# A change to a kernel

A Trainium2 kernel in raw Bass. Each change is traced through the code before it is run; then its result is given, and at the end why.

## The inputs

From the reference program:

~~~python
kernel_name = 'mk_conv_seq_d4_conv_nhwc768_r4_a6371a'
~~~

The reference program's inputs, by name, type and shape:

~~~text
x: float32 [4, 16, 16, 192]
L0_conv_norm1_g: float32 [192]
L0_conv_norm1_b: float32 [192]
L0_conv_qkv_w: float32 [192, 576]
L0_conv_qkv_b: float32 [576]
L0_conv_proj_w: float32 [192, 192]
L0_conv_proj_b: float32 [192]
L0_conv_rel_pos_h: float32 [27, 16]
L0_conv_rel_pos_w: float32 [27, 16]
L0_conv_norm2_g: float32 [192]
L0_conv_norm2_b: float32 [192]
L0_conv_mlp_w1: float32 [192, 768]
L0_conv_mlp_b1: float32 [768]
L0_conv_mlp_w2: float32 [768, 192]
L0_conv_mlp_b2: float32 [192]
L1_conv_wq: float32 [192, 576]
L1_conv_bq: float32 [576]
L1_conv_wk: float32 [192, 576]
L1_conv_bk: float32 [576]
L1_conv_wv: float32 [192, 576]
L1_conv_bv: float32 [576]
L1_conv_rel_pos_0: float32 [31, 48]
L1_conv_rel_pos_1: float32 [31, 48]
L1_conv_wo: float32 [576, 192]
L1_conv_bo: float32 [192]
L1_conv_ln1_scale: float32 [192]
L1_conv_ln1_offset: float32 [192]
L1_conv_ln2_scale: float32 [192]
L1_conv_ln2_offset: float32 [192]
L1_conv_w1: float32 [192, 768]
L1_conv_b1: float32 [768]
L1_conv_w2: float32 [768, 192]
L1_conv_b2: float32 [192]
L2_conv_g1: float32 [192]
L2_conv_beta1: float32 [192]
L2_conv_w_qkv: float32 [192, 576]
L2_conv_b_qkv: float32 [576]
L2_conv_w_proj: float32 [192, 192]
L2_conv_b_proj: float32 [192]
L2_conv_rel_pos_h: float32 [27, 16]
L2_conv_rel_pos_w: float32 [27, 16]
L2_conv_g2: float32 [192]
L2_conv_beta2: float32 [192]
L2_conv_w_fc1: float32 [192, 768]
L2_conv_b_fc1: float32 [768]
L2_conv_w_fc2: float32 [768, 192]
L2_conv_b_fc2: float32 [192]
L3_conv_w1: float32 [2, 8, 24, 24]
L3_conv_b1: float32 [2, 8, 24]
L3_conv_w2: float32 [2, 8, 24, 24]
L3_conv_b2: float32 [2, 8, 24]
~~~

## The kernel

This version passes the check below. Parts that the changes do not touch are left out, as marked.

~~~python
from contextlib import ExitStack
import numpy as np
import concourse.bass as bass
from concourse import mybir
F32 = mybir.dt.float32
F32R = mybir.dt.float32r
ALU = mybir.AluOpType
ACT = mybir.ActivationFunctionType
AX = mybir.AxisListType
NB, IMG, C = 4, 16, 192
TOK = IMG * IMG
NT = NB * TOK
TILES = NT // 128
CK = C // 2
HEADS, HALF = 12, 6
FF = 4 * C
FM = FF // 128
BIG = 2.0 ** 100
EDGE = 14
INNER = EDGE * EDGE
HALF_IN = INNER // 2
RIGHT = IMG * (IMG - EDGE)
BORDER = IMG * IMG - INNER
EDGES = 2 * BORDER
FIRST_EDGE = NB * INNER
PAD_KEYS = INNER - (IMG - EDGE) ** 2
FIRST_PAD = FIRST_EDGE + EDGES
PROBS = 2 * FIRST_EDGE + 2 * EDGES + 4 * EDGES
WINDOWS = 6
FREQ = IMG // 2 + 1
MODES = IMG * FREQ
MT = MODES // 2
NBLK, BS = 8, C // 8
SHRINK = 0.01
class Layer:
    def __init__(self, index, head_dim, window, eps, gelu):
        self.index, self.hd, self.win, self.eps, self.gelu = index, head_dim, window, eps, gelu
        self.pads = IMG % window != 0
        self.dim = HEADS * head_dim
        self.scale = head_dim ** -0.5
        self.per_chunk = CK // head_dim
        self.chunks = HEADS // self.per_chunk
        self.slot = 32 if head_dim == 16 else 64
        self.vcol = 32 if head_dim == 16 else 49
        self.per_group = 128 // self.slot
        self.groups = HEADS // self.per_group
        self.rel = 2 * window - 1
        self.npad = PAD_KEYS if self.pads else 0
        self.keys = NT + self.npad
        self.pc = self.npad // 2
        self.vtiles = 2 * NB + 2 if self.pads else TILES
        self.tiles = 1 if head_dim == 16 else 2
        self.ring = 6 if head_dim == 16 else 4
        parts = 2 if self.tiles == 1 else 1
        self.rel_row = 3 * head_dim if self.tiles == 1 else head_dim
        self.mask_row = self.rel_row + 2 * parts * window
        self.max_row = self.mask_row + (WINDOWS + 2 if self.pads else 0)
        self.rows = self.max_row + 2
# ... lines 59 to 62 left out
        self.pv_heads = 4 if self.pads else 2
        self.pv_steps = 5 if self.pads else 4
        self.max_units = 6 if self.pads else 4
# ... lines 66 to 69 left out
LAYERS = [Layer(0, 16, 14, 1e-5, ACT.Gelu), Layer(1, 48, 16, 1e-5, ACT.Gelu_apprx_tanh),
          Layer(2, 16, 14, 1e-6, ACT.Gelu)]
def border():
    right = [(y, x, 0 if y < EDGE else 2) for y in range(IMG) for x in range(EDGE, IMG)]
    return right + [(y, x, 1) for y in range(EDGE, IMG) for x in range(EDGE)]
def key_constants(L):
# ... lines 76 to 79 left out
    ones = np.ones((2, n), np.float32)
    def place(j, kh, kw):
        hot[w - 1 - kh, :, 0, j] = 1
        hot[w - 1 - kw, :, 1, j] = 1
# ... lines 84 to 108 left out
def query_masks():
    m = np.zeros((WINDOWS + 2, NT), np.float32)
    for b in range(NB):
        for i, (_, _, window) in enumerate(border()):
            j = edge_queries(b // 2).start + b % 2 * BORDER + i
            m[:WINDOWS, j] = -BIG
            m[b % 2 * 3 + window, j] = 0
            m[WINDOWS, j] = -BIG if window == 0 else 0
            m[WINDOWS + 1, j] = -BIG if window == 1 else 0
    return m
def edge_queries(k):
    return slice(FIRST_EDGE + k * EDGES, FIRST_EDGE + (k + 1) * EDGES)
def edge_keys(k):
    at = FIRST_EDGE + k * (EDGES + PAD_KEYS)
    return slice(at, at + EDGES)
def inner_keys(b, part=None):
    if part is None:
        return slice(b * INNER, (b + 1) * INNER)
    return slice(b * INNER + part * HALF_IN, b * INNER + (part + 1) * HALF_IN)
def pad_keys_of(pc):
    half = PAD_KEYS // 2
    return slice(FIRST_PAD + pc * half, FIRST_PAD + (pc + 1) * half)
def fourier():
    pos = np.arange(IMG)
    h, w, kh, kw = np.meshgrid(pos, pos, pos, np.arange(FREQ), indexing="ij")
    ang = 2 * np.pi * ((h * kh + w * kw) % IMG) / IMG
    cos, sin = np.cos(ang).reshape(TOK, MODES) / IMG, np.sin(ang).reshape(TOK, MODES) / IMG
    weight = np.tile(np.where((np.arange(FREQ) == 0) | (np.arange(FREQ) == FREQ - 1), 1.0, 2.0), IMG)
    fwd = np.concatenate([cos, -sin], 1)
    inv = np.stack([(cos * weight).T, (-sin * weight).T])
    fwd = fwd.reshape(2, 128, 2 * MODES).transpose(1, 0, 2)
    inv = inv.reshape(2, 2, MT, TOK).transpose(2, 1, 0, 3)
    return np.ascontiguousarray(fwd, np.float32), np.ascontiguousarray(inv, np.float32)
class Count:
    def __init__(self, nc, ctx, name, per_layer, step=1):
        self.sem = ctx.enter_context(nc.semaphore(name))
        self.base = [sum(per_layer[:i]) for i in range(len(per_layer) + 1)]
        self.step = step
    def at(self, layer, i):
        return self.sem, self.step * (self.base[layer] + i + 1)
SLOTS = max(L.ring for L in LAYERS)
MAX_BANK, TR_BANK, O_BANK = (0, 1), 5, (6, 7)
def alternate(main, extra):
    taken = 0
    for i, step in enumerate(main):
        yield step, False
        while taken * len(main) < (i + 1) * len(extra):
            yield extra[taken], True
            taken += 1
def spread(main, extra):
    return [step for step, _ in alternate(main, extra)] if main else extra
def chunk_units(c):
    return [(kind, c, u) for kind in ("q", "k", "rh", "rw") for u in range(2)]
def first_chunk(L, heads):
    early = [("q", 0, 0)] if L.pads else [("q", 0, 0), ("k", 0, 0)]
    out = [(*unit, 4 + k) for k, unit in enumerate(early)]
    out.append(("turn", 0, 1, 2))
    for k, unit in enumerate(u for u in chunk_units(0) if u not in early):
        out.append((*unit, k % 4))
        if L.pads and unit == ("q", 0, 1):
            out.append(("split", 0, 0, 0))
    out += [("aug", h, 0, 0) for h in range(heads)]
    return out + [("v", t, 0, 4 + 2 * (t % 2)) for t in range(L.vtiles)]
def windowed_attention(L):
    out = first_chunk(L, L.ring)
    later = chunk_units(1)
    out += [(*unit, 2 + k % 2) for k, unit in enumerate(later[:4])]
    ahead = 2
    out += [("max", 0, k, 0) for k in range(L.max_units)]
    out += [("max", 1, k, 0) for k in range(2)] + [("maxT", 0, 0, 0)]
    out += [("max", 1, k, 0) for k in range(2, L.max_units)]
    main, late = [], []
    for h in range(HEADS):
        first = h - L.pv_heads
        values = [("pv", first, k, 0) for k in range(L.pv_steps)] if h and h % L.pv_heads == 0 else []
        for k in range(L.units):
            main.append((("scores", h, k, 0), 2 * INNER if k < NB else 2 * EDGES if k == NB else 4 * EDGES))
            if h == 0 and k in (3, 5) or h == 1 and k in (1, 3):
                if (h, k) == (0, 3):
                    main.append((("split", 1, 0, 0), 0))
                main.append(((*later[4 + 2 * h + k // 4 if h == 0 else 6 + k // 2], TR_BANK), 1024))
            if h == 2 and k == 0:
                main += [(("aug", m, 0, 0), 0) for m in (L.ring, L.ring + 1)]
            if h >= 2 and k == L.units - 1 and h + L.ring < HEADS:
                main.append((("aug", h + L.ring, 0, 0), 0))
            if k < len(values):
                main.append((values[k], 8 * INNER if k < NB else 24 * EDGES))
            main += [(step, 0) for at, step in late if at == k]
        late = []
        if values and h % L.per_group == 0:
            g = h // L.per_group - 1
            main += [(("copy_o", g, 0, 0), 0), (("sums", g, 0, 0), 0)]
            late = [(3, ("inverse", g, 0, 0)), (5, ("divide", g, 0, 0))]
    maxima = [("max", m, k, 0) for m in range(ahead, HEADS) for k in range(L.max_units)]
    end = sum(wide for step, wide in main[:main.index((("scores", HEADS - 2, 0, 0), 2 * INNER))])
    spent, taken, turned = 0, 0, 1
    for step, wide in main:
        out.append(step)
        spent += wide
        least = step[1] * L.units + step[2] + 10 - ahead * L.max_units if step[0] == "scores" else 0
        while taken < len(maxima) and (taken * end < spent * len(maxima) or taken < least):
            out.append(maxima[taken])
            taken += 1
            if turned < ahead + (taken - 2) // L.max_units:
                out.append(("maxT", turned, 0, 0))
                turned += 1
        if taken == len(maxima) and turned < HEADS and step[0] == "scores":
            out.append(("maxT", turned, 0, 0))
            turned += 1
        if step == ("scores", HEADS - 2, 1, 0):
            out.append(("weights", 0, 0, 0))
    g = L.groups - 1
    out += [("pv", HEADS - L.pv_heads, k, 0) for k in range(L.pv_steps)]
    return out + [("copy_o", g, 0, 0), ("sums", g, 0, 0), ("inverse", g, 0, 0), ("divide", g, 0, 0)]
def whole_attention(L):
    out = []
    upfront = L.tiles
    out += first_chunk(L, L.per_chunk)
    units = [unit for c in range(1, L.chunks) for unit in chunk_units(c)]
    beside = [(*unit, 2 + k % 2) for k, unit in enumerate(units[:4 * L.tiles])]
    units = units[4 * L.tiles:]
    out += beside[:2 * L.tiles]
    out += [("max", 0, k, 0) for k in range(4)] + [("max", 1, 0, 0), ("maxT", 0, 0, 0)]
    out += [("max", 1, k, 0) for k in range(1, 4)] + [beside[2 * L.tiles], ("maxT", 1, 0, 0)]
    out += beside[2 * L.tiles + 1:]
    if L.tiles == 2:
        out += [("aug", h, 0, 0) for h in range(L.per_chunk, 2 * L.per_chunk)]
    waiting = list(range(upfront * L.per_chunk, HEADS))
    ready, scored = upfront * L.per_chunk, 0
    def lay_out_heads():
        while waiting and waiting[0] < ready and waiting[0] - L.ring < scored:
            out.append(("aug", waiting.pop(0), 0, 0))
    finished = []
    for h in range(0, HEADS, 2):
        main = [("scores", a, k, 0) for a in (h, h + 1) for k in range(L.units)]
        main += [("pv", h, k, 0) for k in range(NB)]
        maxima = []
        if h + 2 < HEADS:
            maxima = [("max", a, k, 0) for a in (h + 2, h + 3) for k in range(4)] + [("maxT", h + 3, 0, 0)]
            maxima.insert(5, ("maxT", h + 2, 0, 0))
        mine, units = units[:L.per_pair], units[L.per_pair:]
        extra = [(*unit, L.unit_banks[k % len(L.unit_banks)]) for k, unit in enumerate(mine)]
        first = L.tiles - 1 if h else 4
        fill = extra[:first] + spread(maxima[:6], extra[first:]) + maxima[6:]
        for k, part in enumerate(finished):
            fill.insert(min(1 + 3 * k, len(fill)), part)
        for step, filled in alternate(main, fill):
            if not filled:
                out.append(step)
                if step[0] == "scores" and step[2] == L.units - 1:
                    scored = step[1] + 1
                    lay_out_heads()
            else:
                out.append(step)
                if step[0] == "rw" and step[2] == 1:
                    ready = (step[1] + 1) * L.per_chunk
                    lay_out_heads()
        if (h + 2) % L.per_group == 0:
            g = h // L.per_group
            out.append(("copy_o", g, 0, 0))
            out.append(("sums", g, 0, 0))
            finished = [("inverse", g, 0, 0), ("divide", g, 0, 0)]
        else:
            finished = []
        if h == HEADS - 2:
            out.append(("weights", 0, 0, 0))
    out += finished
    assert not units and not waiting
    return out
def attention_steps(L):
    n = L.index
    out = []
    if n == 0:
        out += [("ln", 0, 0, 0), ("turn", 0, 0, 0), ("ln", 0, 1, 0)]
    out += windowed_attention(L) if L.pads else whole_attention(L)
    out += [("proj", t, 0, t) for t in range(TILES)]
    out += [("proj", t, 1, t) for t in range(4)] + [("ln", 1, 0, 0)]
    out += [("proj", t, 1, t) for t in range(4, TILES)] + [("turn", 1, 0, 0), ("ln", 1, 1, 0)]
    out += [("up", m, 0, 4 + m) for m in range(2)] + [("turn", 1, 1, 2)]
    out += [("gelu", m, 0, 4 + m) for m in range(2)]
    out += [(step, m, 0, (m + 2) % 4) for m in range(2, FM) for step in ("up", "gelu")]
    out += [("down", t, 0, 4 + t % 4) for t in range(4)]
    out += [(step, m, 1, m % 4) for m in range(FM) for step in ("up", "gelu")]
    down = [("down", t, 0, 4 + t % 4) for t in range(4, TILES)]
    if n + 1 < len(LAYERS):
        out += [("next_ln", 0, 0, 0), *down[:3], ("next_turn", 0, 0, 0), down[3], ("next_ln", 0, 1, 0)]
# ... lines 295 to 297 left out
def all_steps():
    for L in LAYERS:
        for step, i, u, bank in attention_steps(L):
            if step in ("next_ln", "next_turn"):
                yield LAYERS[L.index + 1], step[5:], i, u, bank
            else:
                yield L, step, i, u, bank
def build(nc, io, out):
    with ExitStack() as ctx:
        _build(nc, ctx, io, out)
def _build(nc, ctx, io, out):
    def sb(where, name, shape, dt=F32):
        return where.enter_context(nc.sbuf_tensor(name, shape, dt))
    def count(name, per_layer, step=1):
        return Count(nc, ctx, name, per_layer, step)
    X = sb(ctx, "X", [128, TILES, C])
    XNOS = sb(ctx, "XNOS", [128, TILES * C])
    XN = XNOS[:, :].rearrange("p (t c) -> p t c", t=TILES)
    OS = XNOS[:, 0:NT].rearrange("p (k t) -> p k t", k=2)
    XT = sb(ctx, "XT", [CK, 2, NT])
    IDN = sb(ctx, "IDN", [128, 128])
    STAT = sb(ctx, "STAT", [128, TILES, 6])
    MV = sb(ctx, "MV", [128, TILES, 2])
    STD = sb(ctx, "STD", [128, TILES])
    RSTD = sb(ctx, "RSTD", [128, TILES])
    EPS = sb(ctx, "EPS", [128, 2])
    WQKV = sb(ctx, "WQKV", [CK, 2, 3 * max(L.dim for L in LAYERS)])
    COL = [sb(ctx, f"COL{L.index}", [128, 8 + 2 * L.chunks + FM]) for L in LAYERS]
    SKB = [sb(ctx, f"SKB{L.index}", [CK, L.chunks]) for L in LAYERS]
    VB = [sb(ctx, f"VB{L.index}", [128, L.dim]) for L in LAYERS]
    B2 = [sb(ctx, f"B2_{L.index}", [128, C]) for L in LAYERS]
    RB = [sb(ctx, f"RB{L.index}", [CK, 2, L.rel, L.per_chunk]) for L in LAYERS]
    PS = ctx.enter_context(nc.psum_tensor("PS", [128, 8, 512], F32))
    mem = []
    for L in LAYERS:
# ... lines 333 to 336 left out
        attn = ExitStack()
        rw = L.per_chunk * L.win
        m["OT"] = sb(attn, f"OT{n}", [128, L.groups, NT])
        m["REL"] = sb(attn, f"REL{n}", [rw, 2, 2, NT] if L.tiles == 1 else [2 * rw, 2, NT], F32R)
        m["QHL"] = sb(attn, f"QHL{n}", [CK, 3 if L.pads else 2, NT], F32R)
        m["KHL"] = sb(attn, f"KHL{n}", [CK, 3 if L.pads else 2, L.keys], F32R)
        m["QA"] = sb(attn, f"QA{n}", [max(L.depth), L.tiles, L.ring, NT], F32R)
        m["KA"] = sb(attn, f"KA{n}", [max(L.depth), L.tiles, L.ring, L.keys], F32R)
        if L.pads:
            m["q"] = XNOS[0:CK, 0:NT]
            m["k"] = m["OT"][0:CK, :, :].rearrange("p g t -> p (g t)")[:, 0:L.keys]
            m["PT"] = sb(attn, f"PT{n}", [EDGES, 4, PROBS])
            m["XP"] = m["PT"][0:CK, 2:4, 0:NT]
            m["KC"], m["QM"] = m["PT"][0:L.rows - L.rel_row, 0, 0:L.keys], m["PT"][0:WINDOWS + 2, 1, 0:NT]
            m["BV"] = sb(attn, f"BV{n}", [L.pc, HEADS, L.slot])
        else:
            m["q"] = sb(attn, f"QD{n}", [CK, NT])[:, :]
            m["k"] = sb(attn, f"KD{n}", [CK, NT])[:, :]
            m["PT"] = sb(attn, f"PT{n}", [128, 2, 2, NT])
            m["KC"] = sb(attn, f"KC{n}", [L.rows - L.rel_row, TOK])[:, :]
        m["NM"] = sb(attn, f"NM{n}", [L.max_rows, 2, L.max_cols // 2])
        m["HL"] = sb(attn, f"HL{n}", [L.max_rows, 2, L.max_cols], F32R)
        m["NR"] = sb(attn, f"NR{n}", [L.max_cols, 2, L.max_rows], F32R)
        m["V"] = sb(attn, f"V{n}", [128, L.vtiles, HEADS * L.vcol + L.slot - L.vcol])
        m["SUMS"] = sb(attn, f"SUMS{n}", [128, 2, L.per_group * NT // 128])
# ... lines 362 to 368 left out
    spectral.enter_context(nc.sbuf_tensor("under_mlp", [128, 11000], F32))
    FW = sb(spectral, "FW", [128, 2, 2 * MODES])
    GI = sb(spectral, "GI", [MT, 2, 2, TOK])
    WS = sb(spectral, "WS", [CK, 2, 2, 2, CK])
# ... lines 373 to 376 left out
    XF = sb(spectral, "XF", [CK, 2, 2, NB * MODES])
    O1 = sb(spectral, "O1", [CK, 2, 2, NB * MODES])
    O2 = sb(spectral, "O2", [MT, 2, NB, 2, 2, CK])
    SH = sb(spectral, "SH", [MT, 2, 2, 2 * C])
    Y = sb(spectral, "Y", [128, TILES, C])
    spectral.close()
    def per(f):
        return [f(L) for L in LAYERS] + [0]
    dve_step = ctx.enter_context(nc.semaphore("dve_step"))
# ... lines 386 to 417 left out
    max_psum = count("max_psum", per(lambda L: HEADS * L.max_units))
    max_done = count("max_done", per(lambda L: HEADS * L.max_units))
    max_hi, max_lo = count("max_hi", [HEADS] * 3 + [0]), count("max_lo", [HEADS] * 3 + [0])
    maxT_psum = count("maxT_psum", [HEADS] * 3 + [0])
    maxT_done = count("maxT_done", [HEADS] * 3 + [0])
    max_row_in = [count(f"max_row_in{p}", per(lambda L: HALF * L.max_dmas), 16)
                  for p in (0, 1)]
    scores_psum = count("scores_psum", per(lambda L: HEADS * L.units))
    probs_done = count("probs_done", per(lambda L: HEADS * L.units))
    pv_done = count("pv_done", per(lambda L: HEADS // L.pv_heads * L.pv_steps))
    o_copied = count("o_copied", per(lambda L: 2 * L.groups))
    one_group = per(lambda L: L.groups)
    sums_in, inv_stored, inv_in = (count(x, one_group, 16) for x in ("sums_in", "inv_stored", "inv_in"))
    sums_inv = count("sums_inv", one_group)
    o_done = count("o_done", per(lambda L: 2 * L.groups))
    proj_psum = count("proj_psum", [TILES] * 3 + [0])
    x_mid = count("x_mid", [TILES] * 3 + [0])
    x_biased = count("x_biased", [2] * 3 + [0])
    up_psum = count("up_psum", [2 * FM] * 3 + [0])
    gelu_done = count("gelu_done", [2 * FM] * 3 + [0])
    down_psum = count("down_psum", [TILES] * 3 + [0])
    x_end = count("x_end", [TILES] * 3 + [0])
    w_prep = count("w_prep", [0, 0, 0, 3])
    fwd_psum, fwd_done = count("fwd_psum", [0, 0, 0, 8]), count("fwd_done", [0, 0, 0, 4])
# ... lines 442 to 448 left out
    def aug_at(L, h):
        return aug_in[h % L.ring].at(L.index, (h // L.ring + 1) * L.aug_dmas - 1)
    def max_row_at(L, h):
        return max_row_in[h % 2].at(L.index, (h // 2 + 1) * L.max_dmas - 1)
    def chunk_read(L, c):
        return [aug_at(L, h) for h in range(c * L.per_chunk, (c + 1) * L.per_chunk)]
    def inverses(L, g):
        return io["inverses"][g * L.per_group:(g + 1) * L.per_group, :]
    def values(L, t, h):
        return mem[L.index]["V"][0:v_rows(L, t), t, h * L.vcol:h * L.vcol + L.slot]
    def image(ap):
        return ap.rearrange("r (b y x) -> r b y x", b=NB, y=IMG)
    def by_window(ap, b=NB):
        first = b * INNER
        edges = ap[:, first:first + b * BORDER].rearrange("r (b e) -> r b e", b=b)
        return (ap[:, 0:first].rearrange("r (b y x) -> r b y x", b=b, y=EDGE),
                edges[:, :, 0:RIGHT].rearrange("r b (y x) -> r b y x", y=IMG),
                edges[:, :, RIGHT:].rearrange("r b (y x) -> r b y x", x=EDGE))
    def by_place(ap):
        return ap[:, :, 0:EDGE, 0:EDGE], ap[:, :, :, EDGE:], ap[:, :, EDGE:, 0:EDGE]
    def rel_views(L, m, step, u, bank, low):
        axis, rows = int(step == "rw"), L.per_chunk * L.win
# ... lines 471 to 483 left out
        src = PS[0:rows, bank, :].rearrange("r (x b y) -> r b y x", b=NB, x=8)
# ... lines 485 to 488 left out
    def v_rows(L, t):
        return 128 if not L.pads else HALF_IN if t < 2 * NB else EDGES
    def raw(ap):
        return ap.bitcast(F32) if ap.dtype == F32R else ap
    block = ctx.enter_context(nc.Block())
    @block.sync
    def _(sp):
# ... lines 496 to 498 left out
        for dst, src in ((IDN[:, :], io["idn"]), (EPS[:, :], io["eps"]), (COL[0][:, :], io["col0"])):
            sp.dma_start(dst, src).then_inc(first_in.sem, 16)
        def load_wqkv(n):
            sp.dma_start(WQKV[:, :, 0:3 * LAYERS[n].dim], io[f"wqkv{n}"]).then_inc(wqkv_in.sem, 16)
# ... lines 503 to 519 left out
        def load_proj(n):
            sp.dma_start(mem[n]["WP"][:, :, :], io[f"wp{n}"]).then_inc(wp_in.sem, 16)
        load_wqkv(0)
        for L in LAYERS:
# ... lines 524 to 530 left out
        for L, step, h, u, bank in all_steps():
# ... lines 532 to 575 left out
            elif step == "weights":
                for wait in chunk_read(L, L.chunks - 1):
                    sp.wait_ge(*wait)
                sp.dma_start(m["W1"][:, :, :], io[f"w1_{n}"]).then_inc(mlp_in.sem, 16)
                sp.dma_start(m["W2"][:, :, :], io[f"w2_{n}"]).then_inc(mlp_in.sem, 16)
            elif step == "sums":
                sp.wait_ge(*o_copied.at(n, 2 * h + 1))
                if h:
                    sp.wait_ge(*sums_inv.at(n, h - 1))
                sp.dma_start(m["SUMS"][:, 0, :], OS[L.hd::L.slot, :, :]).then_inc(sums_in.sem, 16)
            elif step == "inverse":
                sp.wait_ge(*sums_inv.at(n, h))
                sp.dma_start(inverses(L, h).rearrange("g (p c) -> (g p) c", p=L.slot), m["SUMS"][:, 1, :])\
                    .then_inc(inv_stored.sem, 16)
            elif step == "divide":
                if h == 0 and L.pads:
                    sp.wait_ge(*k_lo.at(n, L.chunks - 1))
                sp.wait_ge(*inv_stored.at(n, h))
                sp.dma_start(m["OT"][:, h, :], inverses(L, h).unsqueeze(1).broadcast_to([L.per_group, L.slot, NT]))\
                    .then_inc(inv_in.sem, 16)
            elif step == "proj" and h == 0 and u == 0:
# ... lines 597 to 616 left out
        sp.wait_ge(*y_out.at(3, 1))
    @block.gpsimd
    def _(pool):
        def prepare(L):
            n, m = L.index, mem[L.index]
            if n:
                pool.wait_ge(*x_mid.at(n - 1, TILES - 1))
            nc.gpsimd.memset(m["HL"][:, :, :].bitcast(F32), 0.0).then_inc(hl_zero.sem, 1)
            v = m["V"][:, :, 0:HEADS * L.vcol].rearrange("p t (h d) -> p t h d", h=HEADS)
            for t in range(L.vtiles):
                if L.vcol > L.hd + 1:
                    nc.gpsimd.memset(v[:, t, :, L.hd + 1:], 0.0)
                if L.slot > L.vcol:
                    nc.gpsimd.memset(m["V"][:, t, HEADS * L.vcol:], 0.0)
                ins = nc.gpsimd.memset(v[:, t, :, L.hd:L.hd + 1], 1.0)
            ins.then_inc(v_ones.sem, 1)
            if L.pads:
                pool.wait_ge(*const_in.at(0, 10))
                nc.gpsimd.memset(m["BV"][:, :, L.hd + 1:], 0.0)
                nc.gpsimd.memset(m["BV"][:, :, L.hd:L.hd + 1], 1.0)
                nc.gpsimd.tensor_copy(m["BV"][:, :, 0:L.hd],
                                      VB[n][0:L.pc, :].rearrange("p (h d) -> p h d", h=HEADS))\
                    .then_inc(pad_values.sem, 1)
        prepare(LAYERS[0])
        for L, step, i, u, bank in all_steps():
            n, m = L.index, mem[L.index]
            if step in ("q", "k") and u == 1 and not (L.pads and step == "q"):
# ... lines 644 to 649 left out
                if L.pads:
                    pool.wait_ge(*pad_keys.at(n, i))
                nc.gpsimd.tensor_copy(part[:, 0, :], m[step]).then_inc(hi_done.sem, 1)
                pool.wait_ge(*hi_done.at(n, i))
                if L.pads:
# ... lines 655 to 657 left out
            elif step == "turn" and i == 0 and L.pads:
                pool.wait_ge(*xt_done.at(n, 2 * u + 1))
                for k in range(2):
                    for dst, src in zip(by_window(m["XP"][:, k, :]), by_place(image(XT[:, k, :]))):
                        ins = nc.gpsimd.tensor_copy(dst[:, 2 * u:2 * u + 2], src[:, 2 * u:2 * u + 2])
                ins.then_inc(xp_done.sem, 1)
            elif step == "divide":
                pool.wait_ge(*inv_in.at(n, i))
                for k in range(2):
                    o = m["OT"][:, i, k * 512:(k + 1) * 512]
                    nc.gpsimd.tensor_tensor(o, OS[:, k, :], o, ALU.mult).then_inc(o_done.sem, 1)
            elif step == "ln" and i == 1:
                pool.wait_ge(*xn_done.at(n, TILES + 4 * u + 3))
                for t in range(4 * u, 4 * u + 4):
                    ins = nc.gpsimd.tensor_tensor(X[:, t, :], X[:, t, :], B2[n][:, :], ALU.add)
                ins.then_inc(x_biased.sem, 1)
            elif step == "down" and i == 0 and n + 1 < len(LAYERS):
                prepare(LAYERS[n + 1])
        pool.wait_ge(*spectral_in.at(3, 4))
        nc.gpsimd.tensor_scalar(W1N[:, :, :], WS[:, 0, :, 1, :], -1.0, None, ALU.mult).then_inc(w_prep.sem, 1)
        nc.gpsimd.tensor_copy(W2S[:, :, 0, :, :], WS[:, 1, :, :, :])
        nc.gpsimd.tensor_copy(W2S[:, :, 1, 1, :], WS[:, 1, :, 0, :]).then_inc(w_prep.sem, 1)
        nc.gpsimd.tensor_scalar(W2S[:, :, 1, 0, :], WS[:, 1, :, 1, :], -1.0, None, ALU.mult).then_inc(w_prep.sem, 1)
        for u in range(8):
            pool.wait_ge(*s2_biased.at(3, u))
# ... lines 683 to 687 left out
    def _(act):
        act.wait_ge(*first_in.at(0, 2))
        for L, step, i, u, bank in all_steps():
# ... lines 691 to 697 left out
            elif step == "turn":
                s = i
                g = COL[n][0:CK, 4 * s:4 * s + 4]
                for k in range(2):
                    act.wait_ge(*xt_psum.at(n, 4 * s + 2 * u + k))
                    nc.scalar.activation(XT[:, k, u * 512:(u + 1) * 512], PS[0:CK, bank + k, :], ACT.Identity,
                                         scale=g[:, k:k + 1], bias=g[:, 2 + k:3 + k]).then_inc(xt_done.sem, 1)
            elif step in ("q", "k"):
                if i and u == 0:
# ... lines 707 to 713 left out
                else:
# ... lines 715 to 721 left out
                    for dst, src in pieces:
                        ins = nc.scalar.activation(dst, src, ACT.Identity, bias=SKB[n][:, i:i + 1], scale=L.scale)
                    ins.then_inc(k_done.sem, 1)
            elif step in ("rh", "rw"):
                act.wait_ge(*psum_of[step].at(n, 2 * i + u))
# ... lines 727 to 729 left out
                for dst, src in rel_views(L, m, step, u, bank, 0):
                    ins = nc.scalar.activation(dst, src, ACT.Copy)
                ins.then_inc((rh_hi_done if step == "rh" else rw_hi_done).sem, 1)
            elif step == "scores":
                h, k = i, u
                j = L.units * h + k
                bank = L.score_banks[j % len(L.score_banks)]
                if L.pads:
                    if h >= 4:
                        act.wait_ge(*pv_done.at(n, L.pv_steps * ((h - 4) // L.pv_heads) + min(k, 4)))
                    size, at, wide = ((HALF_IN, 2 * k * INNER, 2 * INNER) if k < 4 else
                                      (EDGES, 2 * FIRST_EDGE, 2 * EDGES) if k == 4 else
                                      (L.pc, 2 * FIRST_EDGE + 2 * EDGES, 4 * EDGES))
                    dst, src = m["PT"][0:size, h % 4, at:at + wide], PS[0:size, bank, 0:wide]
                else:
                    if h >= 2:
                        act.wait_ge(*pv_done.at(n, L.pv_steps * (h // 2 - 1) + 2 * (k // 2) + 1))
                    dst, src = m["PT"][:, h % 2, k % 2, (k // 2) * 512:(k // 2 + 1) * 512], PS[:, bank, :]
                act.wait_ge(*scores_psum.at(n, j))
                nc.scalar.activation(dst, src, ACT.Exp).then_inc(probs_done.sem, 1)
            elif step == "copy_o":
                act.wait_ge(*pv_done.at(n, (i + 1) * L.per_group // L.pv_heads * L.pv_steps - 1))
                if i:
                    act.wait_ge(*o_done.at(n, 2 * i - 1))
                elif L.pads:
                    act.wait_ge(*q_lo.at(n, L.chunks - 1))
                for k in range(2):
# ... lines 757 to 760 left out
                    for dst, src in pieces:
                        ins = nc.scalar.activation(dst, src, ACT.Copy)
                    ins.then_inc(o_copied.sem, 1)
            elif step == "gelu":
                j = FM * u + i
                act.wait_ge(*up_psum.at(n, j))
                b1 = 8 + 2 * L.chunks + i
                nc.scalar.activation(m["HT"][:, i, u * 512:(u + 1) * 512], PS[:, bank, :], L.gelu,
                                     bias=COL[n][:, b1:b1 + 1]).then_inc(gelu_done.sem, 1)
        act.wait_ge(*spectral_in.at(3, 4))
        for u in range(0, 8, 2):
# ... lines 772 to 776 left out
        for u in range(8):
            cc, r, half = u // 4, u // 2 % 2, u % 2
            act.wait_ge(*s1_psum.at(3, u))
            nc.scalar.activation(O1[:, cc, r, half * 2 * MODES:(half + 1) * 2 * MODES], PS[0:CK, u, 0:2 * MODES],
                                 ACT.Relu, bias=SB1[:, cc, r:r + 1]).then_inc(s1_done.sem, 1)
    @block.vector
    def _(dve):
        steps = [0]
        def link(ins):
            steps[0] += 1
            ins.then_inc(dve_step, 1)
            dve.wait_ge(dve_step, steps[0])
        dve.wait_ge(*first_in.at(0, 2))
        for L, step, i, u, bank in all_steps():
            n, m = L.index, mem[L.index]
            if step == "ln":
# ... lines 793 to 795 left out
                for t in tiles:
                    if s == 1:
                        dve.wait_ge(*x_mid.at(n, t))
                    elif n:
                        dve.wait_ge(*x_end.at(n - 1, t))
                    ins = nc.vector.bn_stats(STAT[:, t, :], X[:, t, :])
                link(ins)
                for t in tiles:
                    ins = nc.vector.bn_aggr(MV[:, t, :], STAT[:, t, :])
                ins.then_inc(mean_var.sem, 1)
                dve.wait_ge(*mean_var.at(n, 2 * s + u))
                dve.wait_ge(*std_done.at(n, 2 * s + u))
                link(nc.vector.reciprocal(RSTD[:, 4 * u:4 * u + 4], STD[:, 4 * u:4 * u + 4]))
                if s == 1 and u == 0:
                    dve.wait_ge(*o_done.at(n, 2 * L.groups - 1))
                if 2 * n + s:
                    last = 4 * s + 2 * u + 1 - 4
                    dve.wait_ge(*(xt_psum.at(n, last) if s else xt_psum.at(n - 1, last + 8)))
                for t in tiles:
                    nc.vector.tensor_scalar(XN[:, t, :], X[:, t, :], MV[:, t, 0:1], RSTD[:, t:t + 1],
                                            ALU.subtract, ALU.mult).then_inc(xn_done.sem, 1)
            elif step == "v":
                t = i
                if t == 0:
                    dve.wait_ge(*v_ones.at(n, 0))
                    dve.wait_ge(*const_in.at(0, 10))
                dve.wait_ge(*v_psum.at(n, t))
                nh, rows = HEADS if L.hd == 16 else HEADS // 2, v_rows(L, t)
                v = m["V"][0:rows, t, 0:HEADS * L.vcol].rearrange("p (h d) -> p h d", h=HEADS)
                for g in range(HEADS // nh):
                    ins = nc.vector.tensor_tensor(
                        v[:, g * nh:(g + 1) * nh, 0:L.hd],
                        PS[0:rows, bank + g, 0:nh * L.hd].rearrange("p (h d) -> p h d", h=nh),
                        VB[n][0:rows, g * nh * L.hd:(g + 1) * nh * L.hd].rearrange("p (h d) -> p h d", h=nh), ALU.add)
                ins.then_inc(v_done.sem, 1)
            elif step == "q" and i == 0 and u == 0:
                if n:
                    dve.wait_ge(*const_in.at(0, 10))
                nc.vector.tensor_scalar(SKB[n][:, :], COL[n][0:CK, 8 + L.chunks:8 + 2 * L.chunks], L.scale,
                                        None, ALU.mult).then_inc(skb_done.sem, 1)
            elif step == "split":
                if i:
                    for wait in chunk_read(L, i - 1):
# ... lines 839 to 842 left out
                for k in range(3):
                    ins = nc.vector.tensor_copy(hi[k], src[k])
                ins.then_inc(q_hi.sem, 1)
                dve.wait_ge(*q_hi.at(n, i))
                nc.vector.tensor_copy(m["QHL"][:, 2, :], m["QHL"][:, 0, :].bitcast(F32))
                for k in range(3):
                    ins = nc.vector.tensor_tensor(lo[k], src[k], hi[k].bitcast(F32), ALU.subtract)
                ins.then_inc(q_lo.sem, 1)
            elif step == "k" and u == 0 and L.pads:
                if i:
                    dve.wait_ge(*k_lo.at(n, i - 1))
                nc.vector.tensor_scalar(m["k"][:, FIRST_PAD:FIRST_PAD + PAD_KEYS],
                                        COL[n][0:CK, 8 + L.chunks + i:9 + L.chunks + i].broadcast_to([CK, PAD_KEYS]),
                                        L.scale, None, ALU.mult).then_inc(pad_keys.sem, 1)
            elif step in ("rh", "rw"):
                hi_done, done = (rh_hi_done, rh_done) if step == "rh" else (rw_hi_done, rw_done)
                dve.wait_ge(*hi_done.at(n, 2 * i + u))
                for (lo, src), (hi, _) in zip(rel_views(L, m, step, u, bank, 1), rel_views(L, m, step, u, bank, 0)):
                    ins = nc.vector.tensor_tensor(lo, src, hi.bitcast(F32), ALU.subtract)
                ins.then_inc(done.sem, 1)
            elif step == "max":
                h, p, j = i, i % 2, L.max_units * i + u
# ... lines 865 to 871 left out
                else:
                    dst, src = nm[0:EDGES, 4 + u:5 + u], PS[0:EDGES, bank, 0:EDGES + PAD_KEYS]
                nc.vector.tensor_reduce(dst, src, AX.X, ALU.max, negate=True).then_inc(max_done.sem, 1)
                if u == L.max_units - 1:
                    if h == 0:
# ... lines 877 to 884 left out
                    for full, hi, lo in parts:
                        ins = nc.vector.tensor_copy(hi, full)
                    ins.then_inc(max_hi.sem, 1)
                    dve.wait_ge(*max_hi.at(n, h))
                    for full, hi, lo in parts:
                        ins = nc.vector.tensor_tensor(lo, full, hi.bitcast(F32), ALU.subtract)
                    ins.then_inc(max_lo.sem, 1)
            elif step == "maxT":
                h = i
                dve.wait_ge(*maxT_psum.at(n, h))
                if h >= 2:
                    dve.wait_ge(*max_row_at(L, h - 2))
                nc.vector.tensor_copy(m["NR"][:, h % 2, :], PS[0:L.max_cols, TR_BANK, 0:L.max_rows])\
                    .then_inc(maxT_done.sem, 1)
            elif step == "inverse":
                dve.wait_ge(*sums_in.at(n, i))
                if i:
                    dve.wait_ge(*inv_stored.at(n, i - 1))
                nc.vector.reciprocal(m["SUMS"][:, 1, :], m["SUMS"][:, 0, :]).then_inc(sums_inv.sem, 1)
            elif step == "proj" and u == 1:
                dve.wait_ge(*proj_psum.at(n, i))
                nc.vector.tensor_tensor(X[:, i, :], X[:, i, :], PS[:, bank, 0:C], ALU.add).then_inc(x_mid.sem, 1)
            elif step == "down":
                if i % 4 == 0:
                    dve.wait_ge(*x_biased.at(n, i // 4))
                dve.wait_ge(*down_psum.at(n, i))
                nc.vector.tensor_tensor(X[:, i, :], X[:, i, :], PS[:, bank, 0:C], ALU.add).then_inc(x_end.sem, 1)
        for u in range(1, 8, 2):
            b, cc = divmod(u, 2)
# ... lines 914 to 917 left out
        def shrink(u):
            b, mt = divmod(u, 2)
            dve.wait_ge(*s2_clamped.at(3, u))
            view = "p (c r k) -> p r c k"
            nc.vector.tensor_tensor(O2[:, mt, b, :, :, :], SH[:, 0, u % 2, :].rearrange(view, c=2, r=2),
                                    SH[:, 1, u % 2, :].rearrange(view, c=2, r=2), ALU.subtract)\
                .then_inc(s2_done.sem, 1)
# ... lines 925 to 934 left out
        for t in range(TILES):
            dve.wait_ge(*inv_psum.at(3, t))
            nc.vector.tensor_tensor(Y[:, t, :], X[:, t, :], PS[:, t, 0:C], ALU.add).then_inc(y_done.sem, 1)
    @block.tensor
    def _(pe):
        free_by = {}
        def claim(bank, event):
            if bank in free_by:
                pe.wait_ge(*free_by[bank])
            free_by[bank] = event
        def mm(dst, lhsT, rhs, start, stop, loose=False):
            return nc.tensor.matmul(dst, lhsT, rhs, start=start, stop=stop, skip_group_check=loose)
        pe.wait_ge(*first_in.at(0, 2))
        for L, step, i, u, bank in all_steps():
# ... lines 949 to 1031 left out
            elif step == "scores":
# ... lines 1033 to 1056 left out
                else:
                    for pc in range(2):
                        last = mm(PS[0:L.pc, bank, pc * 2 * EDGES:(pc + 1) * 2 * EDGES],
                                  m["KA"][0:L.rows, 0, s, pad_keys_of(pc)],
                                  m["QA"][0:L.rows, 0, s, FIRST_EDGE:NT], True, True)
                last.then_inc(scores_psum.sem, 1)
            elif step == "pv":
                pair = range(i, i + L.pv_heads)
                if i % L.per_group == 0 and u == 0:
                    for k in range(2):
                        claim(O_BANK[k], o_copied.at(n, 2 * (i // L.per_group) + k))
                if i == 0 and u == 0:
                    pe.wait_ge(*v_done.at(n, L.vtiles - 1))
                o = {(h, k): PS[h % L.per_group * L.slot:(h % L.per_group + 1) * L.slot, O_BANK[k], :]
                     for h in pair for k in range(2)}
                if not L.pads:
                    b = u
                    pe.wait_ge(*probs_done.at(n, L.units * pair[-1] + 2 * (u // 2) + 1))
                    for kc in range(2):
                        for h in pair:
# ... lines 1077 to 1088 left out
                else:
# ... lines 1090 to 1092 left out
                    for e in range(2):
# ... lines 1094 to 1097 left out
                        for pc in range(2):
                            at = 2 * FIRST_EDGE + 2 * EDGES + (2 * pc + e) * EDGES
                            for h in pair:
                                last = mm(o[h, e][:, 2 * INNER:], m["BV"][:, h, :],
                                          m["PT"][0:L.pc, h % 4, at:at + EDGES], False, pc == 1, True)
                last.then_inc(pv_done.sem, 1)
            elif step == "proj":
                t = i
                if t == 0 and u == 0:
                    pe.wait_ge(*wp_in.at(n, 0))
                if u == 0:
                    claim(bank, x_mid.at(n, t))
                groups = (L.groups - 1,) if u else range(L.groups - 1)
                pe.wait_ge(*o_done.at(n, 2 * groups[-1] + t // 4))
                for g in groups:
                    last = mm(PS[:, bank, 0:C], m["OT"][:, g, t * 128:(t + 1) * 128], m["WP"][:, g, :],
                              g == 0, g == L.groups - 1)
                if u:
                    last.then_inc(proj_psum.sem, 1)
            elif step == "up":
                if i == 0 and u == 0:
                    pe.wait_ge(*mlp_in.at(n, 1))
                pe.wait_ge(*xt_done.at(n, 4 + 2 * u + 1))
# ... lines 1121 to 1135 left out
        for bank in range(8):
# ... lines 1137 to 1170 left out
def _pack(inputs):
    def f(name):
        return np.asarray(inputs[name])
    def cols(v, parts):
        return v.reshape(-1, parts).T
    def rows(w, parts):
        return w.reshape(-1, parts, w.shape[-1]).transpose(1, 0, 2)
# ... lines 1178 to 1182 left out
    for L, (prefix, keys) in zip(LAYERS, names):
        n = L.index
        g1, o1, g2, o2, rh, rw, wp, bp, w1, b1, w2, b2 = (f(prefix + k) for k in keys.split())
# ... lines 1186 to 1191 left out
        order = np.concatenate([order, np.arange(2 * L.dim, 3 * L.dim)])
        wqkv, bqkv = wqkv[:, order], bqkv[order]
        col = np.zeros((128, 8 + 2 * L.chunks + FM), np.float32)
        at = 0
        for v, parts in ((g1, CK), (o1, CK), (g2, CK), (o2, CK), (bqkv[:2 * L.dim], CK), (b1, 128)):
            c = cols(v, parts)
            col[:parts, at:at + c.shape[1]] = c
            at += c.shape[1]
        place = np.zeros((L.per_group, L.slot, L.groups, C), np.float32)
        place[:, :L.hd] = wp.reshape(L.groups, L.per_group, L.hd, C).transpose(1, 2, 0, 3)
        place[0, L.hd, 0] = bp
        rb = np.zeros((L.hd, L.per_chunk, 2, L.rel, L.per_chunk), np.float32)
        for i in range(L.per_chunk):
            rb[:, i, 0, :, i] = rh.T
            rb[:, i, 1, :, i] = rw.T
        arrays |= {f"col{n}": col, f"wqkv{n}": rows(wqkv, CK), f"wp{n}": place.reshape(128, L.groups, C),
                   f"rb{n}": rb.reshape(CK, 2, L.rel, L.per_chunk), f"w1_{n}": rows(w1, CK),
                   f"w2_{n}": rows(w2, 128), f"vb{n}": bqkv[2 * L.dim:], f"b2_{n}": b2,
                   f"kc{n}": key_constants(L)}
    arrays["qm"] = query_masks()
    arrays["idn"] = np.eye(128, dtype=np.float32)
    arrays["eps"] = np.tile(np.array([1e-5, 1e-6], np.float32), (128, 1))
    arrays["fwd"], arrays["inv"] = fourier()
    per = CK // BS
# ... lines 1216 to 1224 left out
def kernel(**inputs):
    import concourse.bacc as _bacc
    from concourse.bass_utils import run_bass_kernel_spmd as _run
    nc = _bacc.Bacc("TRN2", target_bir_lowering=False, num_devices=1)
    arrays = _pack(inputs)
    io = {k: nc.dram_tensor(f"in_{k}", v.shape, F32, kind="ExternalInput").ap() for k, v in arrays.items()}
    io["inverses"] = nc.dram_tensor("inverses", (HEADS, NT), F32).ap()
    out = nc.dram_tensor("out_y", (NT, C), F32, kind="ExternalOutput").ap()
    build(nc, io, out)
    r = _run(nc, [{f"in_{k}": v for k, v in arrays.items()}], core_ids=[0])
    return r.results[0]["out_y"].reshape(NB, IMG, IMG, C)
~~~

## The check

Each version is built for the chip and then run in the instruction-level simulator with its race detector on. The run must end, and the outputs must be finite and agree with the reference within bounds. A version can fail by a data race, a semaphore race, a deadlock, NaN or inf, wrong values, a read of memory that it has not written, or a refusal by the build. The simulator fills memory that was never written with NaN and refuses most reads of bytes that still belong to an earlier tile. The race detector takes semaphore waits and drains, with what follows from them, as order. Queue order serves between TensorE's matmuls and transposes, except in the row-tile case below; on another engine it does not order a compute instruction's write after an earlier compute instruction's read, whatever the distance. It also counts as data races, when nothing orders them, two engines on one PSUM bank and 32-partition quadrant, reads included; two matmuls from different row tiles of one tiling mode into one bank and quadrant; and two Pool instructions in which different Q7 cores both read or both write the same 16 partitions, the cores being counted from each operand's start partition. A wait on an engine's compute instruction covers its earlier compute instructions. Most reads of SBUF or PSUM bytes last written under another tensor's name are refused, padding included.

## Change 1, to the kernel above

~~~diff
--- before.py
+++ after.py
@@ -41,7 +41,10 @@
         self.per_chunk = CK // head_dim
         self.chunks = HEADS // self.per_chunk
         self.slot = 32 if head_dim == 16 else 64
-        self.vcol = 32 if head_dim == 16 else 49
+        self.vcol = 32 if head_dim == 16 else 50
+        self.spans = ((0, 0, 16),) if head_dim == 16 else ((1, 0, 31), (33, 31, 48))
+        self.ones = slice(16, 17) if head_dim == 16 else slice(0, 33, 32)
+        self.sum_row = self.ones.start
         self.per_group = 128 // self.slot
         self.groups = HEADS // self.per_group
         self.rel = 2 * window - 1
@@ -172,11 +175,13 @@
 def windowed_attention(L):
     out = first_chunk(L, L.ring)
     later = chunk_units(1)
-    out += [(*unit, 2 + k % 2) for k, unit in enumerate(later[:4])]
     ahead = 2
-    out += [("max", 0, k, 0) for k in range(L.max_units)]
-    out += [("max", 1, k, 0) for k in range(2)] + [("maxT", 0, 0, 0)]
-    out += [("max", 1, k, 0) for k in range(2, L.max_units)]
+    for j in range(ahead * L.max_units):
+        out.append(("max", j // L.max_units, j % L.max_units, 0))
+        if j % 3 == 0:
+            out.append((*later[j // 3], 2 + j // 3 % 2))
+        if j == L.max_units + 1:
+            out.append(("maxT", 0, 0, 0))
     main, late = [], []
     for h in range(HEADS):
         first = h - L.pv_heads
@@ -219,7 +224,7 @@
             out.append(("weights", 0, 0, 0))
     g = L.groups - 1
     out += [("pv", HEADS - L.pv_heads, k, 0) for k in range(L.pv_steps)]
-    return out + [("copy_o", g, 0, 0), ("sums", g, 0, 0), ("inverse", g, 0, 0), ("divide", g, 0, 0)]
+    return out + [("norm", k, 0, 0) for k in range(2)]
 def whole_attention(L):
     out = []
     upfront = L.tiles
@@ -265,9 +270,12 @@
                     lay_out_heads()
         if (h + 2) % L.per_group == 0:
             g = h // L.per_group
-            out.append(("copy_o", g, 0, 0))
-            out.append(("sums", g, 0, 0))
-            finished = [("inverse", g, 0, 0), ("divide", g, 0, 0)]
+            if g < L.groups - 1:
+                out.append(("copy_o", g, 0, 0))
+                out.append(("sums", g, 0, 0))
+                finished = [("inverse", g, 0, 0), ("divide", g, 0, 0)]
+            else:
+                finished = [("norm", k, 0, 0) for k in range(2)]
         else:
             finished = []
         if h == HEADS - 2:
@@ -281,8 +289,8 @@
     if n == 0:
         out += [("ln", 0, 0, 0), ("turn", 0, 0, 0), ("ln", 0, 1, 0)]
     out += windowed_attention(L) if L.pads else whole_attention(L)
-    out += [("proj", t, 0, t) for t in range(TILES)]
-    out += [("proj", t, 1, t) for t in range(4)] + [("ln", 1, 0, 0)]
+    out += [("proj", t, 0, t) for t in range(6)]
+    out += [("proj", t, 1, t) for t in range(4)] + [("ln", 1, 0, 0)] + [("proj", t, 0, t) for t in (6, 7)]
     out += [("proj", t, 1, t) for t in range(4, TILES)] + [("turn", 1, 0, 0), ("ln", 1, 1, 0)]
     out += [("up", m, 0, 4 + m) for m in range(2)] + [("turn", 1, 1, 2)]
     out += [("gelu", m, 0, 4 + m) for m in range(2)]
@@ -345,7 +353,7 @@
         if L.pads:
             m["q"] = XNOS[0:CK, 0:NT]
             m["k"] = m["OT"][0:CK, :, :].rearrange("p g t -> p (g t)")[:, 0:L.keys]
-            m["PT"] = sb(attn, f"PT{n}", [EDGES, 4, PROBS])
+            m["PT"] = sb(attn, f"PT{n}", [128, 4, PROBS])
             m["XP"] = m["PT"][0:CK, 2:4, 0:NT]
             m["KC"], m["QM"] = m["PT"][0:L.rows - L.rel_row, 0, 0:L.keys], m["PT"][0:WINDOWS + 2, 1, 0:NT]
             m["BV"] = sb(attn, f"BV{n}", [L.pc, HEADS, L.slot])
@@ -425,11 +433,12 @@
     scores_psum = count("scores_psum", per(lambda L: HEADS * L.units))
     probs_done = count("probs_done", per(lambda L: HEADS * L.units))
     pv_done = count("pv_done", per(lambda L: HEADS // L.pv_heads * L.pv_steps))
-    o_copied = count("o_copied", per(lambda L: 2 * L.groups))
-    one_group = per(lambda L: L.groups)
+    o_copied = count("o_copied", per(lambda L: 2 * L.groups - 2))
+    one_group = per(lambda L: L.groups - 1)
     sums_in, inv_stored, inv_in = (count(x, one_group, 16) for x in ("sums_in", "inv_stored", "inv_in"))
     sums_inv = count("sums_inv", one_group)
-    o_done = count("o_done", per(lambda L: 2 * L.groups))
+    o_done = count("o_done", per(lambda L: 2 * L.groups - 2))
+    o_last = count("o_last", [2, 2, 2, 0])
     proj_psum = count("proj_psum", [TILES] * 3 + [0])
     x_mid = count("x_mid", [TILES] * 3 + [0])
     x_biased = count("x_biased", [2] * 3 + [0])
@@ -582,7 +591,7 @@
                 sp.wait_ge(*o_copied.at(n, 2 * h + 1))
                 if h:
                     sp.wait_ge(*sums_inv.at(n, h - 1))
-                sp.dma_start(m["SUMS"][:, 0, :], OS[L.hd::L.slot, :, :]).then_inc(sums_in.sem, 16)
+                sp.dma_start(m["SUMS"][:, 0, :], OS[L.sum_row::L.slot, :, :]).then_inc(sums_in.sem, 16)
             elif step == "inverse":
                 sp.wait_ge(*sums_inv.at(n, h))
                 sp.dma_start(inverses(L, h).rearrange("g (p c) -> (g p) c", p=L.slot), m["SUMS"][:, 1, :])\
@@ -624,11 +633,11 @@
             nc.gpsimd.memset(m["HL"][:, :, :].bitcast(F32), 0.0).then_inc(hl_zero.sem, 1)
             v = m["V"][:, :, 0:HEADS * L.vcol].rearrange("p t (h d) -> p t h d", h=HEADS)
             for t in range(L.vtiles):
-                if L.vcol > L.hd + 1:
+                if L.pads:
                     nc.gpsimd.memset(v[:, t, :, L.hd + 1:], 0.0)
                 if L.slot > L.vcol:
                     nc.gpsimd.memset(m["V"][:, t, HEADS * L.vcol:], 0.0)
-                ins = nc.gpsimd.memset(v[:, t, :, L.hd:L.hd + 1], 1.0)
+                ins = nc.gpsimd.memset(v[:, t, :, L.ones], 1.0)
             ins.then_inc(v_ones.sem, 1)
             if L.pads:
                 pool.wait_ge(*const_in.at(0, 10))
@@ -807,7 +816,7 @@
                 dve.wait_ge(*std_done.at(n, 2 * s + u))
                 link(nc.vector.reciprocal(RSTD[:, 4 * u:4 * u + 4], STD[:, 4 * u:4 * u + 4]))
                 if s == 1 and u == 0:
-                    dve.wait_ge(*o_done.at(n, 2 * L.groups - 1))
+                    dve.wait_ge(*o_done.at(n, 2 * L.groups - 3))
                 if 2 * n + s:
                     last = 4 * s + 2 * u + 1 - 4
                     dve.wait_ge(*(xt_psum.at(n, last) if s else xt_psum.at(n - 1, last + 8)))
@@ -823,10 +832,11 @@
                 nh, rows = HEADS if L.hd == 16 else HEADS // 2, v_rows(L, t)
                 v = m["V"][0:rows, t, 0:HEADS * L.vcol].rearrange("p (h d) -> p h d", h=HEADS)
                 for g in range(HEADS // nh):
-                    ins = nc.vector.tensor_tensor(
-                        v[:, g * nh:(g + 1) * nh, 0:L.hd],
-                        PS[0:rows, bank + g, 0:nh * L.hd].rearrange("p (h d) -> p h d", h=nh),
-                        VB[n][0:rows, g * nh * L.hd:(g + 1) * nh * L.hd].rearrange("p (h d) -> p h d", h=nh), ALU.add)
+                    src = PS[0:rows, bank + g, 0:nh * L.hd].rearrange("p (h d) -> p h d", h=nh)
+                    bias = VB[n][0:rows, g * nh * L.hd:(g + 1) * nh * L.hd].rearrange("p (h d) -> p h d", h=nh)
+                    for at, first, end in L.spans:
+                        ins = nc.vector.tensor_tensor(v[:, g * nh:(g + 1) * nh, at:at + end - first],
+                                                      src[:, :, first:end], bias[:, :, first:end], ALU.add)
                 ins.then_inc(v_done.sem, 1)
             elif step == "q" and i == 0 and u == 0:
                 if n:
@@ -901,6 +911,22 @@
                 if i:
                     dve.wait_ge(*inv_stored.at(n, i - 1))
                 nc.vector.reciprocal(m["SUMS"][:, 1, :], m["SUMS"][:, 0, :]).then_inc(sums_inv.sem, 1)
+            elif step == "norm":
+                dve.wait_ge(*pv_done.at(n, HEADS // L.pv_heads * L.pv_steps - 1))
+                o = PS[:, O_BANK[i], :]
+                turned = m["PT"][:, 0, i * 1024:i * 1024 + 1024] if L.pads else m["PT"][:, i, 0, :]
+                sums, rows = turned[:, 0:512].rearrange("p (b c) -> p b c", c=32), turned[:, 512:]
+                inv = m["SUMS"][:, 0, i * 16:(i + 1) * 16] if L.pads else m["SUMS"][:, i, 0:16]
+                link(nc.vector.transpose(turned[:, 0:512], o))
+                link(nc.vector.reciprocal(inv, sums[:, :, L.sum_row]))
+                link(nc.vector.transpose(rows, inv.unsqueeze(2).broadcast_to([128, 16, 32])))
+                pieces = [(m["OT"][:, L.groups - 1, i * 512:(i + 1) * 512], o, rows)]
+                if L.pads:
+                    pieces = zip(by_place(pieces[0][0].rearrange("p (b y x) -> p b y x", b=2, y=IMG)),
+                                 by_window(o, 2), by_window(rows, 2))
+                for dst, src, by in pieces:
+                    ins = nc.vector.tensor_tensor(dst, src, by, ALU.mult)
+                ins.then_inc(o_last.sem, 1)
             elif step == "proj" and u == 1:
                 dve.wait_ge(*proj_psum.at(n, i))
                 nc.vector.tensor_tensor(X[:, i, :], X[:, i, :], PS[:, bank, 0:C], ALU.add).then_inc(x_mid.sem, 1)
@@ -1064,7 +1090,8 @@
                 pair = range(i, i + L.pv_heads)
                 if i % L.per_group == 0 and u == 0:
                     for k in range(2):
-                        claim(O_BANK[k], o_copied.at(n, 2 * (i // L.per_group) + k))
+                        g = i // L.per_group
+                        claim(O_BANK[k], o_copied.at(n, 2 * g + k) if g < L.groups - 1 else o_last.at(n, k))
                 if i == 0 and u == 0:
                     pe.wait_ge(*v_done.at(n, L.vtiles - 1))
                 o = {(h, k): PS[h % L.per_group * L.slot:(h % L.per_group + 1) * L.slot, O_BANK[k], :]
@@ -1108,7 +1135,7 @@
                 if u == 0:
                     claim(bank, x_mid.at(n, t))
                 groups = (L.groups - 1,) if u else range(L.groups - 1)
-                pe.wait_ge(*o_done.at(n, 2 * groups[-1] + t // 4))
+                pe.wait_ge(*(o_last.at(n, t // 4) if u else o_done.at(n, 2 * groups[-1] + t // 4)))
                 for g in groups:
                     last = mm(PS[:, bank, 0:C], m["OT"][:, g, t * 128:(t + 1) * 128], m["WP"][:, g, :],
                               g == 0, g == L.groups - 1)
@@ -1198,8 +1225,10 @@
             col[:parts, at:at + c.shape[1]] = c
             at += c.shape[1]
         place = np.zeros((L.per_group, L.slot, L.groups, C), np.float32)
-        place[:, :L.hd] = wp.reshape(L.groups, L.per_group, L.hd, C).transpose(1, 2, 0, 3)
-        place[0, L.hd, 0] = bp
+        heads = wp.reshape(L.groups, L.per_group, L.hd, C).transpose(1, 2, 0, 3)
+        for row, first, end in L.spans:
+            place[:, row:row + end - first] = heads[:, first:end]
+        place[0, L.sum_row, 0] = bp
         rb = np.zeros((L.hd, L.per_chunk, 2, L.rel, L.per_chunk), np.float32)
         for i in range(L.per_chunk):
             rb[:, i, 0, :, i] = rh.T
~~~

### Trace

1. Inventory.
- Layer: vcol 50, `spans`, `ones`, `sum_row` (V columns, sum rows).
- `windowed_attention`: chunk 1 units in banks 2 and 3 interleave with the first 12 maxima; the tail becomes `norm` 0 and 1.
- `whole_attention`: the last group drops copy_o, sums, inverse and divide for `norm`.
- `attention_steps`: proj (6,0) and (7,0) come after ln 1.
- PT grows from 120 to 128 partitions.
- Counts: o_copied, sums_in, inv_stored, inv_in, sums_inv and o_done shrink by one group; `o_last` is new.
- SP sums source row, Pool memsets, DVE ln wait and v adds change.
- New DVE `norm`: banks 6/7, PT, SUMS, OT.
- PE claim and proj wait; `_pack` placement and bias row.

2. V layout, head_dim 48. Ones sit at columns 0 and 32. Spans write 1:32 from 0:31 and 33:50 from 31:48, so columns 0..49 are all covered. `values` reads h*50 to h*50+64. Head 11 reads 550..613, and 600..613 are memset to zero because slot 64 > vcol 50. The tensor width is 600+14 = 614. Other heads read finite neighbour columns, and `place` is zero in rows 50..63. For head_dim 16, span (0,0,16) and ones 16:17 give the old layout, and `if L.pads` picks the same layers as the old condition. Nothing is unwritten.

3. Bias and projection rows. `place[0, L.sum_row, 0] = bp` needs sum × inverse = 1 in group 0, which still takes the old path. `OS[L.sum_row::L.slot]` reads partitions 0 and 64, or 16, 48, 80, 112, with the same shape as before. Row 32 of `place` stays zero. The values agree.

4. Windowed reorder. j = 0, 3, 6, 9 emits later[0..3] (q0, q1, k0, k1) in banks 2, 3, 2, 3; maxT 0 comes at j = 7, after the last head 0 maximum (j = 5). DVE's pad key write at j = 6 waits for k_lo of chunk 0, which Pool makes from earlier steps. No cycle appears in the printed lines.

5. `norm` arithmetic. The first transpose gives turned[32P+c, 32b+r] = o[32P+r, 32b+c]. Column sum_row of each block is the row of sums of that 32-partition quadrant. With slot 64, row 32 also holds a sum, which is why there are two ones columns. The reciprocal yields [128,16]; the broadcast transpose spreads it over 32 rows. Output column 32b+c gets inv[32P+c, b], which matches o. Windowed column order is handled by `by_window(o, 2)`: 392+120 = 512. The Trainium skill's VectorE page gives the DVE transpose as 32×32 blocks, which fits. Operand shapes are [128,512] against [128,16,32], equal in element count; whether the builder accepts that is not visible. The PSUM source is a read, and all outputs are SBUF fp32. The multiply has one PSUM input.

6. PT as scratch. Windowed: `PT[:, 0, i*1024:...]` ends at 2048 of 2288. Its readers are the head 8 pv matmuls, covered by the last pv_done (heads 8..11). ACT's exp writes were awaited by PE through probs_done. Partitions 120..127 are now allocated and are written before being read. Whole: `PT[:, i, 0, :]` is free by the same wait. Each `link` waits for its own instruction, so transpose, reciprocal, transpose and multiply are chained.

7. OT. The last group's slab has no other writer now. Windowed `k` overlays the first 1216 columns of flattened OT, while group 2 starts at 2048. ln 1 writes XN over OS after o_done of group groups-2, index 2*groups-3, and `norm` does not use OS. This closes.

8. PSUM. PE claims banks 6/7 for the last group with `o_last`; proj 6 and 7 with u=0 claim those banks and so wait for o_last 0 and 1. In DVE order `norm` precedes proj additions, and it waits only on pv_done, so there is no deadlock. proj u=1 waits for `o_last.at(n, t // 4)`, the slab half it reads.

9. SUMS, windowed. `SUMS[:, 0, i*16:(i+1)*16]` lies in 32 columns. The former writer is the sums DMA, awaited by DVE through sums_in. The former reader is DVE's own reciprocal into half 1; the linked transpose before the write covers it. Half 1, read by the store DMA, is untouched. Ordered.

10. SUMS, whole (layer 1). per_group = 2, so each half has 16 columns, and `m["SUMS"][:, i, 0:16]` with i = 1 overwrites all of half 1. Who reads half 1? SP at inverse 4: `sp.dma_start(inverses(L, h)..., m["SUMS"][:, 1, :])`, incrementing inv_stored. Is that DMA known complete to DVE before norm 1 writes? In the old scheme the protection was inverse i waiting `inv_stored.at(n, i - 1)`; inverse 5 would have waited inv_stored 4. Inverse 5 is gone, and `norm` holds only the pv_done wait.

11. Indirect chains for inv_stored 4, taken in issue order. Group 4 (heads 8, 9) gives copy_o 4 and sums 4; inverse 4 follows scores (10,0), divide 4 comes later among heads 10 and 11, then norm 0 and 1.
- SP waits inv_stored 4 at divide 4, then issues the broadcast, inv_in 4. After it only `weights` remains before proj; mlp_in is waited for at `up`.
- Pool waits inv_in 4 and increments o_done 8 and 9. Of the o_done counts, ACT's copy_o 4 waits only for o_done 7 (group 3). Copy_o 5, which waited o_done 9, has been removed.
- PE waits for o_copied 6 and 7 (group 3's) at group 4, for pv (8), and for o_copied 8 and 9 at group 5, for pv (10); those precede sums 4. Its probs_done waits come from ACT, which waits on pv_done and scores_psum.
- Maxima and maxT for heads 10 and 11 are scheduled in the h = 8 pass, and aug 11 is laid out once head 7 is scored, so row and layout DMAs are scheduled before divide 4.
- PE first waits o_done 8 at proj (0,0), after the last pv. DVE waits o_done 9 at ln 1, after both norms.
No edge leads from the store's completion to the norm 1 reciprocal.

12. Could norm's own links help? They count DVE instructions, and a DMA's read is not among them. The Trainium skill's DMA page says the ordering an author has is the completion semaphore. sums_inv orders the earlier reciprocal before the DMA starts, not the DMA's read before the next write. Half 0 with i = 0 is safe: sums_in 4 was awaited and the DVE reader is covered.

13. Forecast. The riskiest-looking accesses (PT, banks 6/7, OT) close by pv_done and o_last. In layer 1 the reciprocal of norm 1 writes SUMS half 1 against the unwaited inverse store DMA of group 4. Usually the store would finish in time, so values would hold, but the race detector counts order. A data race is expected; a build refusal over the transpose's shapes is a lesser possibility.

Verdict before the run: it fails with a data race (chance of passing: 10 in 100).

### Result

The version failed with a data race.

~~~text
RaceCondition: Single-core race (core 0)
WRITE(SUMS1) without proper synchronization with prior op READ(SUMS1) that updates inv_stored to 112, but this WRITE only waited on inv_stored >= 96. The prior op is SDMA packets on HWDGE queue of SP (qSPDynamicHW) engines 0,1,2,3,4,5,6,7,8,9,10,11,12,13,14,15 (#208 on engine 0).
Prior Instruction I-431 :  SP DMACopy wait:S[sums_inv]>=7 out=[dt.float32@inverses_set+8192:[[16, 128], [1, 16]]] in=[dt.float32@SUMS1_set+16:[[32, 128], [1, 16]]] queue=qSPDynamicHW mode=Copy oob_is_err=True cce_op=AluOpType.bypass single_packet=False ant_dge_precooked=True  update:S[inv_stored]+=16
Current Instruction I-2742 : DVE Reciprocal wait:S[dve_step]>=22 out=[dt.float32@SUMS1_set+16:[[32, 128], [1, 16]]] in=[dt.float32@PT1_set+2048:[[4096, 128], [32, 16]]]  update:S[dve_step]++1
~~~

## Trying a fix

Steps 10, 11 and 13 found it. I-431, group 4's inverse store, reads `SUMS1` half 1 and brings `inv_stored` to 112; I-2742, norm 1's reciprocal, overwrites it having waited only for 96. `norm` must wait for the last remaining store, group `L.groups - 2`.

~~~diff
--- before.py
+++ after.py
@@ -914,4 +914,5 @@
             elif step == "norm":
                 dve.wait_ge(*pv_done.at(n, HEADS // L.pv_heads * L.pv_steps - 1))
+                dve.wait_ge(*inv_stored.at(n, L.groups - 2))
                 o = PS[:, O_BANK[i], :]
                 turned = m["PT"][:, 0, i * 1024:i * 1024 + 1024] if L.pads else m["PT"][:, i, 0, :]
~~~

In layer 1 the new wait is for 16 * (2 + 4 + 1) = 112, exactly the store's completion. SP issues that store after `sums_inv` 4, which DVE has signalled earlier, and inverse 4 precedes both norms, so no cycle appears. The next increment of `inv_stored` needs a later DVE reciprocal. The wait is redundant in windowed layers. The remaining risk is a later fault in layer 1, layer 2 or the projection, hidden so far. Chance of passing: 88 in 100.

The patched version passed the check.

The run confirms that the wait in `norm` orders the store's read before the reciprocal in layer 1, and that no hidden fault fails this check; it was not run on a chip. The patch cures the fault and keeps all of change 1. It orders more than needed: norm 0 in layer 1 and both norms in the windowed layers also wait, though they write no half 1. By the printed lines, norm 1 of layer 1 could instead put its reciprocals into half 0, as norm 0 does: norm 0's linked transpose has read that half by then. That was not run.

## Why change 1 failed

The rule that decides the case is in the Trainium skill's DMA page: only the full completion count shows that a DMA is done. DVE's order and its `link` waits say nothing of a read by SP's store.

Before the change, inverse 5 waited for `inv_stored.at(n, i - 1)`, the store of group 4, before it rewrote half 1; with that kernel's per-layer counts 3, 6, 3 the value was 16·(3+4+1) = 128.

On a chip the hazard is real: a late store would write some of group 5's inverses to the DRAM rows of group 4. Timing probably hides it in most runs; not run.

The trace in hindsight. Step 10 decided it, by asking what replaced the removed inverse 5, and step 11 found no chain from the store to the norm 1 reciprocal. Step 5 left open whether the builder takes the [128,512] against [128,16,32] transpose; the build and the patched version settle that. Step 11's place for inverse 4 rests partly on `L.per_pair`, whose lines are left out, and step 4 on the printed lines alone; neither bears on the fault.

To carry over. When a change removes a step and lets a new one reuse its buffer, list the waits that the removed step carried. Check that the new writer still comes after the full completion count of any DMA that reads or writes the buffer, by its own wait or through a chain of waits, in each half and each layer shape.
